# Column-strip matmuls in the convolution loop, with a new interleaving of the Vector engine's kernel-generation and step-table work

A Trainium2 kernel in raw Bass, reviewed for correctness before it was run.

## The reference

~~~python
import numpy as np
import jax
import jax.numpy as jnp
def _softmax(x, axis=-1):
    return jax.nn.softmax(x, axis=axis)
def _gelu(x):
    return jax.nn.gelu(x, approximate=True)
def _silu(x):
    return jax.nn.silu(x)
def _sigmoid(x):
    return jax.nn.sigmoid(x)
def _layernorm(x, axis=-1, eps=1e-05):
    m = jnp.mean(x, axis=axis, keepdims=True)
    v = jnp.var(x, axis=axis, keepdims=True)
    return (x - m) / jnp.sqrt(v + eps)
def _scatter_add(tgt, idx, src, axis=0):
    return tgt.at[idx].add(src)
def _segment_sum(src, seg, n):
    return jax.ops.segment_sum(src, seg, n)
kernel_name = 'mk_cond_resid_d4_seqx_r4_9d0153'
def setup_inputs(seed: int=0):
    np.random.seed(seed)
    _w = jnp.asarray
    def _rec_inputs():
        import jax
        import jax.numpy as jnp
        _rk = jax.random.key(seed)
        x = -0.0003929 + 0.9999 * jax.random.normal(jax.random.fold_in(_rk, 1), (32, 64, 1024), jnp.float32)
        _lenS = 64 - jax.random.randint(jax.random.fold_in(_rk, 7), (32,), 0, max(1, 64 // 4) + 1, jnp.int32)
        _lenS2 = 64 - jax.random.randint(jax.random.fold_in(_rk, 8), (32,), 0, max(1, 64 // 4) + 1, jnp.int32)
        itok_B_78_3631 = jax.random.randint(jax.random.fold_in(_rk, 11), (32,), 78, 908, jnp.int32)
        itok_B_0_15 = jax.random.randint(jax.random.fold_in(_rk, 12), (32,), 0, 16, jnp.int32)
        itok_B_1_14 = jax.random.randint(jax.random.fold_in(_rk, 13), (32,), 1, 15, jnp.int32)
        itok_B_2_6 = jax.random.randint(jax.random.fold_in(_rk, 14), (32,), 2, 7, jnp.int32)
        return (x, itok_B_78_3631, itok_B_0_15, itok_B_1_14, itok_B_2_6)
    x, itok_B_78_3631, itok_B_0_15, itok_B_1_14, itok_B_2_6 = _rec_inputs()
    def _L0_cond_setup():
        import math
        import jax, jax.numpy as jnp
        import numpy as np
        B, H, N, L = (16, 64, 64, 1024)
        DT_MIN, DT_MAX = (0.001, 0.1)
        def _get_kernel(log_dt, C, log_A_real, A_imag, length):
            dt = jnp.exp(log_dt)
            Cc = C[..., 0] + 1j * C[..., 1]
            A = -jnp.exp(log_A_real) + 1j * A_imag
            dtA = A * dt[:, None]
            Ct = Cc * (jnp.exp(dtA) - 1.0) / A
            P = dtA[:, :, None] * jnp.arange(length, dtype=jnp.float32)
            K = 2.0 * jnp.einsum('hn,hnl->hl', Ct, jnp.exp(P)).real
            return K
        key = jax.random.key(seed)
        ks = jax.random.split(key, 5)
        u = jax.random.normal(ks[0], (B, H, L), dtype=jnp.float32)
        log_dt = jax.random.uniform(ks[1], (H,), dtype=jnp.float32) * (math.log(DT_MAX) - math.log(DT_MIN)) + math.log(DT_MIN)
        C = jax.random.normal(ks[2], (H, N, 2), dtype=jnp.float32)
        log_A_real = jnp.log(0.5 * jnp.ones((H, N), dtype=jnp.float32))
        A_imag = math.pi * jnp.broadcast_to(jnp.arange(N, dtype=jnp.float32), (H, N))
        D = jax.random.normal(ks[3], (H,), dtype=jnp.float32)
        length = jax.random.randint(ks[4], (B,), 1, L + 1, dtype=jnp.int32)
        return {'u': u, 'log_dt': log_dt, 'C': C, 'log_A_real': log_A_real, 'A_imag': A_imag, 'D': D, 'length': length}
    _L0_cond_all = _L0_cond_setup()
    _L0_cond_in = {k: v for k, v in _L0_cond_all.items() if k in ('log_dt', 'C', 'log_A_real', 'A_imag', 'D')}
    del _L0_cond_all
    def _L1_cond_setup():
        import jax, jax.numpy as jnp
        import numpy as np
        MAX_LORAS = 16
        IN, OUT = (1024, 1024)
        B, S = (8, 512)
        key = jax.random.key(seed)
        k1, k2, k3 = jax.random.split(key, 3)
        x = jax.random.normal(k1, (B, S, IN), dtype=jnp.float32)
        adapter_ids = jax.random.randint(k2, (B,), 0, MAX_LORAS)
        weight = jax.random.normal(k3, (MAX_LORAS, OUT, IN), dtype=jnp.float32) * 0.02
        return {'x': x, 'adapter_ids': adapter_ids, 'weight': weight}
    _L1_cond_all = _L1_cond_setup()
    _L1_cond_in = {k: v for k, v in _L1_cond_all.items() if k in ('weight',)}
    del _L1_cond_all
    def _L2_cond_setup():
        import jax, jax.numpy as jnp
        import numpy as np
        B, S, D_IN = (8, 512, 1024)
        A, D_OUT = (16, 1024)
        key = jax.random.key(seed)
        k1, k2, k3 = jax.random.split(key, 3)
        x = jax.random.normal(k1, (B, S, D_IN), dtype=jnp.float32)
        weight = jax.random.normal(k2, (A, D_OUT, D_IN), dtype=jnp.float32) * 0.02
        adapter_ids = jax.random.randint(k3, (B,), 0, A, dtype=jnp.int64)
        return {'x': x, 'weight': weight, 'adapter_ids': adapter_ids}
    _L2_cond_all = _L2_cond_setup()
    _L2_cond_in = {k: v for k, v in _L2_cond_all.items() if k in ('weight',)}
    del _L2_cond_all
    def _L3_cond_setup():
        import jax, jax.numpy as jnp
        import numpy as np
        B, N, H, F = (4, 128, 1024, 2752)
        L, R, RANK = (1, 16, 16)
        SCALE = 0.5
        key = jax.random.key(seed)
        ks = jax.random.split(key, 12)
        nrm = lambda k, shape, fan: jax.random.normal(k, shape, jnp.float32) * fan ** (-0.5)
        inp = {'x': jax.random.normal(ks[0], (B, N, H), jnp.float32), 'W_gate': nrm(ks[1], (F, H), H), 'W_up': nrm(ks[2], (F, H), H), 'W_down': nrm(ks[3], (H, F), F), 'A_gate': nrm(ks[4], (L, R, RANK, H), H), 'B_gate': nrm(ks[5], (L, R, F, RANK), RANK), 'A_up': nrm(ks[6], (L, R, RANK, H), H), 'B_up': nrm(ks[7], (L, R, F, RANK), RANK), 'A_down': nrm(ks[8], (L, R, RANK, F), F), 'B_down': nrm(ks[9], (L, R, H, RANK), RANK), 'lora_indices': jax.random.randint(ks[10], (B,), 0, R), 'layer_idx': 0}
        return inp
    _L3_cond_all = _L3_cond_setup()
    _L3_cond_in = {k: v for k, v in _L3_cond_all.items() if k in ('W_gate', 'W_up', 'W_down', 'A_gate', 'B_gate', 'A_up', 'B_up', 'A_down', 'B_down')}
    del _L3_cond_all
    return {'x': x, 'itok_B_78_3631': itok_B_78_3631, 'itok_B_0_15': itok_B_0_15, 'itok_B_1_14': itok_B_1_14, 'itok_B_2_6': itok_B_2_6, 'L0_cond_log_dt': _L0_cond_in['log_dt'], 'L0_cond_C': _L0_cond_in['C'], 'L0_cond_log_A_real': _L0_cond_in['log_A_real'], 'L0_cond_A_imag': _L0_cond_in['A_imag'], 'L0_cond_D': _L0_cond_in['D'], 'L1_cond_weight': _L1_cond_in['weight'], 'L2_cond_weight': _L2_cond_in['weight'], 'L3_cond_W_gate': _L3_cond_in['W_gate'], 'L3_cond_W_up': _L3_cond_in['W_up'], 'L3_cond_W_down': _L3_cond_in['W_down'], 'L3_cond_A_gate': _L3_cond_in['A_gate'], 'L3_cond_B_gate': _L3_cond_in['B_gate'], 'L3_cond_A_up': _L3_cond_in['A_up'], 'L3_cond_B_up': _L3_cond_in['B_up'], 'L3_cond_A_down': _L3_cond_in['A_down'], 'L3_cond_B_down': _L3_cond_in['B_down']}
def reference(x, itok_B_78_3631, itok_B_0_15, itok_B_1_14, itok_B_2_6, L0_cond_log_dt, L0_cond_C, L0_cond_log_A_real, L0_cond_A_imag, L0_cond_D, L1_cond_weight, L2_cond_weight, L3_cond_W_gate, L3_cond_W_up, L3_cond_W_down, L3_cond_A_gate, L3_cond_B_gate, L3_cond_A_up, L3_cond_B_up, L3_cond_A_down, L3_cond_B_down):
    import jax
    import jax.numpy as jnp
    def _L0_cond_ref(u, log_dt, C, log_A_real, A_imag, D, length):
        import math
        import jax, jax.numpy as jnp
        import numpy as np
        B, H, N, L = (16, 64, 64, 1024)
        DT_MIN, DT_MAX = (0.001, 0.1)
        def _get_kernel(log_dt, C, log_A_real, A_imag, length):
            dt = jnp.exp(log_dt)
            Cc = C[..., 0] + 1j * C[..., 1]
            A = -jnp.exp(log_A_real) + 1j * A_imag
            dtA = A * dt[:, None]
            Ct = Cc * (jnp.exp(dtA) - 1.0) / A
            P = dtA[:, :, None] * jnp.arange(length, dtype=jnp.float32)
            K = 2.0 * jnp.einsum('hn,hnl->hl', Ct, jnp.exp(P)).real
            return K
        Bq, Hq, Lq = u.shape
        K = _get_kernel(log_dt, C, log_A_real, A_imag, Lq)
        n = 2 * Lq
        kf = jnp.fft.rfft(K, n=n)
        uf = jnp.fft.rfft(u, n=n)
        y = jnp.fft.irfft(uf * kf[None], n=n)[..., :Lq]
        y = y + u * D[:, None]
        mask = (jnp.arange(Lq)[None, :] < length[:, None]).astype(u.dtype)
        return y * mask[:, None, :]
    def _L1_cond_ref(x, adapter_ids, weight):
        import jax, jax.numpy as jnp
        import numpy as np
        MAX_LORAS = 16
        IN, OUT = (1024, 1024)
        B, S = (8, 512)
        w = weight[adapter_ids]
        return jnp.einsum('bsi,boi->bso', x, w)
    def _L2_cond_ref(x, weight, adapter_ids):
        import jax, jax.numpy as jnp
        import numpy as np
        B, S, D_IN = (8, 512, 1024)
        A, D_OUT = (16, 1024)
        w = weight[adapter_ids]
        return jnp.einsum('bij,bkj->bik', x, w)
    def _L3_cond_ref(x, W_gate, W_up, W_down, A_gate, B_gate, A_up, B_up, A_down, B_down, lora_indices, layer_idx):
        import jax, jax.numpy as jnp
        import numpy as np
        B, N, H, F = (4, 128, 1024, 2752)
        L, R, RANK = (1, 16, 16)
        SCALE = 0.5
        def lora_add(base, inp, A, B):
            Ab = A[layer_idx][lora_indices]
            Bb = B[layer_idx][lora_indices]
            t = jnp.einsum('bri,bni->bnr', Ab, inp)
            return base + jnp.einsum('bor,bnr->bno', Bb, t) * SCALE
        gate = lora_add(jnp.einsum('bnh,fh->bnf', x, W_gate), x, A_gate, B_gate)
        up = lora_add(jnp.einsum('bnh,fh->bnf', x, W_up), x, A_up, B_up)
        act = jax.nn.silu(gate) * up
        down = lora_add(jnp.einsum('bnf,hf->bnh', act, W_down), act, A_down, B_down)
        return down
    x = x + _L0_cond_ref(x, L0_cond_log_dt, L0_cond_C, L0_cond_log_A_real, L0_cond_A_imag, L0_cond_D, itok_B_78_3631)
    x = x + _L1_cond_ref(x, itok_B_0_15, L1_cond_weight)
    x = x + _L2_cond_ref(x, L2_cond_weight, itok_B_1_14)
    x = x + _L3_cond_ref(x, L3_cond_W_gate, L3_cond_W_up, L3_cond_W_down, L3_cond_A_gate, L3_cond_B_gate, L3_cond_A_up, L3_cond_B_up, L3_cond_A_down, L3_cond_B_down, itok_B_2_6, 0)
    return x
_drawn_inputs = setup_inputs
def setup_inputs(seed=0):
    import zlib
    import numpy as np
    out = dict(_drawn_inputs(seed))
    spreads = {'L0_cond_log_A_real': (-0.6931471824645996, 0.2)}
    factors = {}
    for name, (base, spread) in spreads.items():
        noise = np.random.default_rng([zlib.crc32(name.encode()), seed]).standard_normal(out[name].shape)
        drawn = base * np.exp(spread * noise) if base else spread * noise
        out[name] = jnp.asarray(drawn.astype(out[name].dtype))
    for name, factor in factors.items():
        out[name] = (out[name] * factor).astype(out[name].dtype)
    return out
~~~

## The kernel before

This version passed the check below.

Parts that the change does not touch are left out, as marked.

~~~python
import math
from contextlib import ExitStack
import concourse.bass as bass
from concourse import mybir
F32 = mybir.dt.float32
F32R = mybir.dt.float32r
I32 = mybir.dt.int32
ALU = mybir.AluOpType
ACT = mybir.ActivationFunctionType
P = 128
B, H, L = 32, 64, 1024
LT = L // P
ROWS = B * H
NS = 64
KB = 32
KPAD = P + L
CH = 8
NCHUNK = H // CH
AHEAD = 2
TG = 2
RING = 4
PAIRS = CH // TG
assert PAIRS == RING == 4
WC = 4
WK = LT // 2
WN = L // 2
NPICK = 16
STEPS = (B + NPICK) // 2
SPARE = 3
assert STEPS <= B
FF = 2752
FT = -(-FF // P)
HALF = FF % P
TILE = 512
NTILE = ROWS // TILE
TB = TILE // H
R = 16
NST = 2
SEQ = B // NST
GR = 4
GS = SEQ // GR
GC = GS * H
KH = LT // 2
OPS_AT = 32768
ROWS_AT = OPS_AT + (18 * TILE + TILE) * 4
SPLIT = 8
GATHERED = SEQ * 3 * 16
TURN = 4
LAST_BANKS = (3, 4, 5)
STRIPS = 4
SW = P // STRIPS
CHUNK_LINKS = 11
assert HALF == P // 2 and ROWS_AT == (B + SPARE) * LT * H * 4
A11, S2, A12, S1, S3, A22, S4 = range(7)
B11, T2, B21, T1, T3, T4, B22 = range(7)
K0, K1 = S3, S4
HI = [6, 0, 8, 1, 12, 10, 4]
LO = [7, 3, 9, 2, 13, 11, 5]
CHUNK_HI = [6, 8, 0, 2]
CHUNK_LO = [7, 9, 1, 3]
P1, P6, P2, L11, P5, P7, P4, L21, L22, P3, L12 = range(1, 12)
USED = (P1, P6, P2, P5, P7, P4, P3)
V_U2, V_G0, V_SILU0, V_U4, V_U3, V_UP1, V_UP0, V_ACT0, V_RANK1, V_G1, V_SILU1, V_ACT1 = range(1, 13)
BANK_A, BANK_B, BANK_C, BANK_D, BANK_E, BANK_F, BANK_AD = range(7)
RANK_BANK = (1, 2)
PLACE_BANK, PLACE_REST = (6, 1), (4, 0)
SPANS = ((0, 3 * H), (5 * H, 8 * H), (2 * H, 6 * H))
TERMS_AT = (0, 4 * H, 7 * H)
TERMS = 11 * H
WHOLE_SPANS = ((0, 4 * H), (4 * H, 8 * H), (2 * H, 6 * H))
RANK_ROWS = (((0, 0, 48), (48, 0, 48), (96, 0, 32)),
             ((0, 80, 48), (48, 80, 48), (96, 96, 32)),
             ((0, 48, 32), (32, 48, 32), (64, 32, 64)))
RANK_LOADS = 16 * sum(len(pieces) for pieces in RANK_ROWS)
CHOSEN = (((0, 0, 48), (48, 64, 48), (96, 0, 32)),
          ((0, 16, 48), (48, 80, 48), (96, 32, 32)),
          ((0, 48, 16), (16, 0, 16), (32, 112, 16), (48, 64, 16), (64, 32, 32), (96, 0, 32)))
assert GC == 4 * H and 2 * GC == TILE and TERMS_AT[2] + GC == TERMS
GROUPS = 5
DOWN = ("d1", "d5", "l11", "d2", "d6", "l21", "d4", "d7", "l12", "d3", "l22")
SIDES = {p: GROUPS if p[0] == "d" else 2 for p in DOWN}
ROWS_OF = {p: GROUPS if p[0] == "d" else 1 for p in DOWN}
SIDE_AT = {p: sum(SIDES[q] for q in DOWN[:i]) for i, p in enumerate(DOWN)}
ROW_AT = {p: sum(ROWS_OF[q] for q in DOWN[:i]) for i, p in enumerate(DOWN)}
NSIDE, NROW = sum(SIDES.values()), sum(ROWS_OF.values())
PANELS = [(p, g) for p in DOWN for g in range(SIDES[p])]
ROW_END = [SIDE_AT[p] + (g if p[0] == "d" else 1) for p in DOWN for g in range(ROWS_OF[p])]
SIDE_FROM = {"d1": (0, 0), "d5": (1, 0), "d6": (0, 0), "d2": (0, 1), "d7": (1, 1), "d4": (1, 1), "d3": (0, 1)}
ROW_FROM = {"d1": (0, 0), "d5": (0, 0), "d6": (1, 1), "d2": (0, 1), "d7": (0, 0), "d4": (0, 1), "d3": (1, 1)}
QUARTER = {"l11": (0, 0), "l12": (0, 1), "l21": (1, 0), "l22": (1, 1)}
SUMMED_SIDE = ("d5", "d6", "d7", "d3")
SUMMED_ROW = ("d5", "d6", "d4", "d7")
RAWS = 3
BANKS = {"d1": 0, "d5": 4, "d2": 0, "l11": 0, "d6": 4, "d4": 0, "l21": 0, "d7": 4, "d3": 0, "l12": 0, "l22": 4}
NSUM, NTAKE = 4 * GROUPS, 14
AFTER_SHORT = tuple(SIDE_AT[p] for p in ("d2", "d4", "d3"))
def at_step(st, u, e):
# ... lines 98 to 100 left out
def strips_done(st, u):
    return u * STRIPS + st * FT * STRIPS
def sides(st, n):
    return st * NSIDE + n
# ... lines 105 to 114 left out
PI = float.fromhex("0x1.921fb4p+1")
TWO_PI = 2 * math.pi
# ... lines 117 to 120 left out
MAGIC = 1.5 * 2 ** 23
def build(nc, ins, out):
    with ExitStack() as ctx:
        sem = lambda name: ctx.enter_context(nc.semaphore(name))
        def sb(stack, name, shape, dt=F32):
            return stack.enter_context(nc.sbuf_tensor(name, shape, dt))
        kpad = nc.dram_tensor("kpad", [H, KPAD], F32).ap()
        xs = nc.dram_tensor("kept_rows", [P, B, LT, H], F32).ap()
        acts = nc.dram_tensor("kept_acts", [NST, 2, FT, P, TILE], F32).ap()
        lora_a = nc.dram_tensor("picked_a", [NST, GR, P, 2, GS, LT * R], F32).ap()
        lora_ad = nc.dram_tensor("picked_ad", [NST, P, SEQ, FT, R], F32).ap()
        lora_b = nc.dram_tensor("picked_b", [NST, FT, P, 2, 2 * P], F32).ap()
        lora_bd = nc.dram_tensor("picked_bd", [NST, 2, 2, HALF, LT, P], F32).ap()
        Xs = ExitStack()
        X = sb(Xs, "X", [P, B + SPARE, LT, H])
        region = nc.sbuf_base
        REGION = 100 * 1024
        with ExitStack() as s:
            toep = sb(s, "toep", [P, RING, TG, L])
            u = sb(s, "u", [P, RING, TG, LT, B])
            urev = sb(s, "urev", [P, RING, TG, LT, B])
            par = sb(s, "par", [P, 5, H])
            drow = sb(s, "drow", [1, H])
# ... lines 144 to 181 left out
        with ExitStack() as s:
# ... lines 183 to 190 left out
            W = sb(s, "W", [P, WC, WK, WN])
# ... lines 192 to 216 left out
        with placed(OPS_AT) as s:
# ... lines 218 to 221 left out
            assert nc.sbuf_base == floor + ROWS_AT
            rows = [sb(s, f"rows{k}", [P, KH, TILE], F32R) for k in range(14)]
            raw = sb(s, "raw", [P, 4, TILE])
            tmp = sb(s, "tmp", [P, 6, TILE])
# ... lines 226 to 279 left out
        ps = ctx.enter_context(nc.psum_tensor("ps", [P, 8, 512], F32))
# ... lines 281 to 385 left out
        KBANK = 6
# ... lines 387 to 389 left out
        def _(sp):
# ... lines 391 to 399 left out
            def load_toeplitz(g, i):
                base = kpad[bass.ds(g * TG, TG), 1:1 + L]
                src = bass.AP(tensor=base.tensor, offset=base.offset, ap=[[1, P], [KPAD, TG], [1, L]])
                sp.dma_start(toep[:, i], src).then_inc(toep_in[i], 16)
            def load_first_toeplitz():
                for e in range(TG):
                    base = kpad[e:e + 1, 1:1 + L]
                    src = bass.AP(tensor=base.tensor, offset=base.offset, ap=[[1, P], [KPAD, 1], [1, L]])
                    sp.dma_start(toep[:, 0, e:e + 1], src).then_inc(first_toep if e == 0 else toep_in[0], 16)
            def reload(c, k):
                q = c * PAIRS + k
                sp.wait_ge(conv_done, q - (RING - 1))
                if k == PAIRS:
                    sp.wait_ge(k_out, c * 16 + 32)
                load_toeplitz(q, k % RING)
                sp.wait_ge(x1_done, q - (RING - 1))
                load_inputs(q, k % RING)
            for q in range(RING):
# ... lines 418 to 435 left out
            for layer, w in enumerate((ins["w1"], ins["w2"])):
                count = sp.value_load(counts[layer:layer + 1, 0:1], min_val=B // 2, max_val=STEPS)
                with sp.Fori(1 - layer, count) as it:
                    pick = sp.value_load(table[layer:layer + 1, 0, bass.ds(it, 1)],
                                         min_val=0, max_val=NPICK - 1)
                    for c in range(WC):
                        sp.wait_ge(w_lo, (it + before) * WC + (c + 1))
                        sp.dma_start(W[:, c], w[bass.ds(pick, 1), c].rearrange("a p i o -> (a p) i o")
                                     ).then_inc(w_in[c], 16)
# ... lines 445 to 463 left out
            def first_loads():
# ... lines 465 to 469 left out
                group(1)
                sp.wait_ge(w_lo, before * WC + 3)
                load_last()
                group(2)
# ... lines 474 to 503 left out
            def store_acts(st, u):
                rows = HALF if isinstance(u, int) and u == 0 else P
                for j, (act_, ready) in enumerate(((s0, V_ACT0), (s1, V_ACT1))):
                    sp.wait_ge(evict, emptied(st, u, ready))
                    sp.dma_start(acts[st, j, bass.ds(u, 1), 0:rows].rearrange("a p w -> (a p) w"),
                                 act_[0:rows]).then_inc(act_out, 16)
            def next_ranks(st, u):
                sp.wait_ge(lt_lo, u + (st * FT + 1))
# ... lines 512 to 769 left out
        def _(act):
# ... lines 771 to 823 left out
            act.wait_ge(table_ready, 1)
            act.wait_ge(k_out, NCHUNK * 16)
            base = 0
            for layer in range(2):
# ... lines 828 to 860 left out
            def operand_hi(i, src):
                copy(rows[HI[i]][:], src).then_inc(bop_hi, 1)
            def rows_hi_of(i, j, half):
                copy(by_rows(rows[HI[i]][:]), rows_in(0, j, half)).then_inc(bop_hi, 1)
            def blocks_hi_of(i, j, half):
                for k in range(KH):
# ... lines 867 to 1035 left out
            def first_carry(st):
                act.wait_ge(evict, emptied(st, FT - 1, V_ACT1))
                act.wait_ge(act_out, acts_out(st, FT))
                act.wait_ge(panel_done, sides(st, SIDE_AT["d5"]))
                copy(carry, ps[:, 0:4]).then_inc(carried, 1)
            def new_rows_hi(n):
                if n == 25:
# ... lines 1043 to 1134 left out
        def _(dve):
            V = nc.vector
            linked = [0]
            def link(ins, before=0):
                linked[0] += 1
                ins.then_inc(dve_link, 1)
                dve.wait_ge(dve_link, before + linked[0])
            def round_turns(t, before=0):
                link(V.tensor_scalar(t, t, MAGIC, -MAGIC, ALU.add, ALU.add), before)
            def expm1_of(x, n, r, q, two):
# ... lines 1145 to 1152 left out
                link(V.tensor_scalar(two, n, 127.0, float(2 ** 23), ALU.add, ALU.mult))
            def tt(out_, a, b, op, before=0):
                link(V.tensor_tensor(out=out_, in0=a, in1=b, op=op), before)
            V.memset(tick[:, 0:1], 0.0).then_inc(conv_free, RING)
            V.memset(tick[:, 1:2], 0.0).then_inc(w_lo, WC)
            link(V.memset(ex[:], 0.0))
# ... lines 1159 to 1176 left out
            all_k = kk[:].unsqueeze(1).to_broadcast([P, CH, 2 * KB])
            def phases(c, before=0):
                V.tensor_tensor(out=mag[:], in0=over_k(dta[:, 0], c, 2 * KB), in1=all_k,
                                op=ALU.mult).then_inc(mag_arg, 1)
# ... lines 1181 to 1183 left out
                for i, part in enumerate((TWO_PI_1, TWO_PI_2)):
                    link(V.scalar_tensor_tensor(out=red[:], in0=turn[:], scalar=-part,
                                                in1=ang[:] if i == 0 else red[:],
                                                op0=ALU.mult, op1=ALU.add), before)
            def quarter_turns(c, before=0):
                link(V.tensor_scalar(red[:], red[:], quarter[:, 1:2], PI, ALU.add, ALU.min), before)
                link(V.tensor_scalar(red[:], red[:], -PI, None, ALU.max), before)
# ... lines 1191 to 1194 left out
                V.tensor_scalar(red2[:], red2[:], PI, -PI, ALU.min, ALU.max).then_inc(sin_arg, 1)
            def powers(c, before=0):
                dve.wait_ge(exp_done, c + 1)
                dve.wait_ge(sin_done, c * 2 + 2)
# ... lines 1199 to 1204 left out
                V.tensor_tensor(out=sin1[:, :, KB:2 * KB], in0=sin1[:, :, KB:2 * KB],
                                in1=over_k(ct[:, 0], c, KB), op=ALU.mult)
                tt(sin2[:], sin2[:], over_k(ct[:, 1], c, KB), ALU.mult, before)
                V.tensor_tensor(out=ge[:, :, KB:2 * KB], in0=sin1[:, :, KB:2 * KB], in1=sin2[:],
                                op=ALU.add).then_inc(ge_ready, 1)
            def add_d(c):
                dve.wait_ge(k_copied, c + 1)
                V.tensor_tensor(out=ksb[0:1, :, 0:1], in0=ksb[0:1, :, 0:1],
                                in1=drow[0:1, bass.ds(c * CH, CH)].unsqueeze(2), op=ALU.add).then_inc(k_ready, 1)
            def add_conv(c, i):
                q = c * PAIRS + i
                dve.wait_ge(conv_done, q + 1)
                mi = masked[:, i % 2].rearrange("p e l b -> p e (l b)")
                V.tensor_tensor(out=mi, in0=bank(i % RING).rearrange("p (e w) -> p e w", e=2),
                                in1=lmask[:].rearrange("p l b -> p (l b)").unsqueeze(1)
                                .to_broadcast([P, 2, LT * B]), op=ALU.mult).then_inc(conv_free, 1)
                dve.wait_ge(conv_free, q + (RING + 1))
                V.tensor_tensor(out=X[:, 0:B].rearrange("p b l h -> p h l b")[:, bass.ds(c * CH + 2 * i, 2)],
                                in0=masked[:, i % 2], in1=u[:, i % RING],
                                op=ALU.add).then_inc(x1_done, 1)
            factors = [0]
# ... lines 1226 to 1236 left out
            one = ebi[:].bitcast(F32)
            half, whole = ex[:, 10:12], ex[:, 4:6]
            x, twice = dta[:, 0], lambda a: a.to_broadcast([P, 2, H])
            cr, ci = par[:, 3:4], par[:, 4:5]
# ... lines 1241 to 1246 left out
            turns_done()
            turn_op(V.tensor_scalar(whole, half, 1 / TWO_PI, None, ALU.mult))
            factors_done()
            factor_op(V.tensor_scalar(n, n, MAGIC, -MAGIC, ALU.add, ALU.add))
# ... lines 1251 to 1254 left out
            turns_done()
            turn_op(V.tensor_scalar(whole, whole, MAGIC, -MAGIC, ALU.add, ALU.add))
            factors_done()
            factor_op(V.scalar_tensor_tensor(out=r, in0=n, scalar=-LN2_1, in1=x, op0=ALU.mult, op1=ALU.add))
            turns_done()
            turn_op(V.scalar_tensor_tensor(out=ex[:, 8:10], in0=whole, scalar=-TWO_PI_1, in1=half,
                                           op0=ALU.mult, op1=ALU.add))
            factors_done()
            factor_op(V.scalar_tensor_tensor(out=r, in0=n, scalar=-LN2_2, in1=r, op0=ALU.mult, op1=ALU.add))
            turns_done()
            turn_op(V.scalar_tensor_tensor(out=ex[:, 8:10], in0=whole, scalar=-TWO_PI_2, in1=ex[:, 8:10],
                                           op0=ALU.mult, op1=ALU.add))
            factors_done()
# ... lines 1268 to 1338 left out
            factors_done()
            powers(0)
            dve.wait_ge(drow_in, 16)
            add_d(0)
            phases(1)
            quarter_turns(1)
            powers(1)
            dve.wait_ge(length_in, 16)
            link(V.tensor_copy(lenf[:], leni[:]))
            tt(lmask[:], lenf[:].unsqueeze(1).to_broadcast([P, LT, B]),
               lpos[:].unsqueeze(2).to_broadcast([P, LT, B]), ALU.is_gt)
            over_b = lambda a, n: a.unsqueeze(1).to_broadcast([2, n, B])
            of_b = lambda a: a.unsqueeze(2).to_broadcast([2, B, B])
            pick, rank, floor, odd, even, step = (pk[:, i] for i in range(6))
            def rank_sequences():
                dve.wait_ge(ids_in, 16)
                dve.wait_ge(consts, 16)
                link(V.tensor_copy(pick, picki[:]))
                tt(pair[:], of_b(pick), over_b(pick, B), ALU.is_equal)
                tt(pair[:], pair[:], tri[:], ALU.mult)
                link(V.reduce_sum(rank, pair[:], axis=mybir.AxisListType.X))
                link(V.tensor_scalar(floor, rank, 0.5, -0.25, ALU.mult, ALU.add))
                round_turns(floor)
            def number_steps():
                link(V.scalar_tensor_tensor(out=odd, in0=floor, scalar=-2.0, in1=rank, op0=ALU.mult, op1=ALU.add))
                link(V.tensor_scalar(even, odd, -1.0, 1.0, ALU.mult, ALU.add))
                tt(pair[:], of_b(pick), over_b(pick, B), ALU.is_gt)
                tt(pair[:], pair[:], over_b(even, B), ALU.mult)
                link(V.reduce_sum(step, pair[:], axis=mybir.AxisListType.X))
                tt(step, step, floor, ALU.add)
            def count_steps():
                link(V.reduce_max(found[:, 0, 0:1], step, axis=mybir.AxisListType.X))
                link(V.tensor_scalar_add(found[:, 0, 0:1], found[:, 0, 0:1], 1.0))
                link(V.tensor_copy(counts[:], found[:, 0, 0:1]))
                tt(hit[1][:], over_b(step, STEPS), steps[:].unsqueeze(2).to_broadcast([2, STEPS, B]), ALU.is_equal)
                tt(hit[0][:], hit[1][:], over_b(even, STEPS), ALU.mult)
                tt(hit[1][:], hit[1][:], over_b(odd, STEPS), ALU.mult)
            def find_members():
                for k in range(2):
                    link(V.reduce_sum(found[:, k], hit[k][:], axis=mybir.AxisListType.X))
                tt(pair[:, 0:STEPS], hit[0][:], over_b(pick, STEPS), ALU.mult)
                link(V.reduce_sum(found[:, 2], pair[:, 0:STEPS], axis=mybir.AxisListType.X))
            def place_members():
                for k in range(2):
                    tt(hit[k][:], hit[k][:], over_b(seqs[:], STEPS), ALU.mult)
                    link(V.reduce_sum(found[:, 3 + k], hit[k][:], axis=mybir.AxisListType.X))
                link(V.tensor_scalar(found[:, 0:2], found[:, 0:2], -1.0, 1.0, ALU.mult, ALU.add))
                tt(found[:, 0:2], found[:, 0:2], spare[:], ALU.mult)
                tt(found[:, 3:5], found[:, 3:5], found[:, 0:2], ALU.add)
                V.tensor_copy(table[:], found[:, 2:5]).then_inc(table_ready, 1)
            add_d(1)
            setup_links = linked[0]
            def one_group(c, before=0):
                add_conv(c, 0)
                phases(c + AHEAD, before)
                add_conv(c, 1)
                quarter_turns(c + AHEAD, before)
                add_conv(c, 2)
                powers(c + AHEAD, before)
                add_conv(c, 3)
                add_d(c + AHEAD)
            LOOPED = 2
            with dve.Fori(0, LOOPED) as c:
                linked[0] = setup_links
                one_group(c, c * CHUNK_LINKS)
                assert linked[0] - setup_links == CHUNK_LINKS
            linked[0] = setup_links + LOOPED * CHUNK_LINKS
            rank_sequences()
            stages = [number_steps, count_steps, find_members, place_members]
            for c in range(LOOPED, NCHUNK - AHEAD):
                one_group(c)
                stages[c - LOOPED]()
            for i in range(PAIRS):
                add_conv(NCHUNK - 2, i)
            dve.wait_ge(table_ready, 1)
            V.memset(tick[:, 2:3], 0.0).then_inc(chunk_done, WC)
            V.memset(tick[:, 7:8], 0.0).then_inc(turned, 1)
            V.memset(tick[:, 5:6], 0.0).then_inc(rows_cut, 2)
            V.memset(tick[:, 4:5], 0.0).then_inc(prod_copied, 3)
            def cut_chunk(g, c):
                dve.wait_ge(w_hi, g * WC + (c + 1))
                V.tensor_tensor(out=wl[c][:], in0=W[:, c], in1=wh[c][:].bitcast(F32),
                                op=ALU.subtract).then_inc(w_lo, 1)
            def places(s, at):
                return [dve.value_load(table[at:at + 1, 1 + k, bass.ds(s, 1)],
                                       min_val=0, max_val=B + SPARE - 1) for k in range(2)]
            count = dve.value_load(counts[0:1, 0:1], min_val=B // 2, max_val=STEPS)
            both = places(0, 0)
            cut_chunk(0, 0)
            add_conv(NCHUNK - 1, 0)
            cut_chunk(0, 1)
            for i in range(1, PAIRS - 1):
                add_conv(NCHUNK - 1, i)
            def add_last_conv():
                i = PAIRS - 1
                chan = (NCHUNK - 1) * CH + 2 * i
                for n, (e, first, end) in enumerate(((0, 0, LT), (1, 0, WK), (1, WK, LT))):
                    if first:
                        dve.wait_ge(conv_done, H // TG)
                    else:
                        dve.wait_ge(last_parts, n + 1)
                    done = ps[:, LAST_BANKS[n], 0:LT * B].rearrange("p (l b) -> p l b", l=LT)[:, first:end]
                    V.tensor_tensor(out=masked[:, i % 2, e, first:end], in0=done, in1=lmask[:, first:end],
                                    op=ALU.mult).then_inc(part_masked, 1)
                    dve.wait_ge(part_masked, n + 1)
                    V.tensor_tensor(out=X[:, 0:B].rearrange("p b l h -> p h l b")[:, chan + e, first:end],
                                    in0=masked[:, i % 2, e, first:end], in1=u[:, i % RING, e, first:end],
                                    op=ALU.add).then_inc(x1_done if first else early_rows, 1)
            add_last_conv()
            dve.wait_ge(x1_done, H // TG)
            dve.wait_ge(early_rows, 2)
            V.memset(tick[:, 3:4], 0.0).then_inc(step_added, 2)
            def step_rows_lo(both, g, half):
                lts = slice(half * WK, (half + 1) * WK)
                for k, seq in enumerate(both):
                    dve.wait_ge(rows_hi, g * 4 + (2 * half + k + 1))
                    mine = slice(k * H, (k + 1) * H)
                    V.tensor_tensor(out=rl[:, lts, mine],
                                    in0=X[:, bass.ds(seq, 1), lts].rearrange("p a l h -> p (a l) h"),
                                    in1=rh[:, lts, mine].bitcast(F32), op=ALU.subtract).then_inc(rows_cut, 1)
            def turned_rows(seq, k, at, n):
                rows = X[:, bass.ds(seq, 1), at * WK:(at + n) * WK].rearrange("p a l h -> p (a l) h")
                return V.tensor_tensor(out=rows, in0=ps[:, TURN + at:TURN + at + n].rearrange(
                    "p c (l w) -> p (c l) w", w=2 * H)[:, :, k * H:(k + 1) * H], in1=rows, op=ALU.add)
            def add_step(s, g):
                for k, seq in enumerate(places(s, layer)):
# ... lines 1465 to 1519 left out
            def rows_lo_of(i, j, half, count):
                dve.wait_ge(bop_hi, count)
                sub(by_rows(rows[LO[i]][:]), rows_in(j, half), by_rows(rows[HI[i]][:]).bitcast(F32)).then_inc(bop_lo, 1)
            def block_lo_of(i, j, half, k, count):
                dve.wait_ge(bop_hi, count)
                b0 = j * TB
                one = lambda place: rows[place][:, k].rearrange("p (b h) -> p b h", h=H)
                sub(one(LO[i]), X[:, b0:b0 + TB, half * KH + k], one(HI[i]).bitcast(F32)).then_inc(bop_lo, 1)
            def operand_lo(i, src, count):
                dve.wait_ge(bop_hi, count)
                sub(rows[LO[i]][:], src, rows[HI[i]][:].bitcast(F32)).then_inc(bop_lo, 1)
            def group_lo_of(g):
                dve.wait_ge(ap_hi, 2 * g + 2)
# ... lines 1533 to 1556 left out
            def ranks_lo(st, u):
                dve.wait_ge(lt_hi, u + (st * FT + 1))
                ends, rest = slice(96, P), slice(HALF, P)
                sub(lt[ends, 0:2], lraw[ends, 0:2], lt[ends, 0:2].bitcast(F32))
                sub(lt[rest, 2], lraw[rest, 2], lt[rest, 2].bitcast(F32)).then_inc(lt_lo, 1)
            def add_weights(st, u):
# ... lines 1563 to 1749 left out
            def take(st, p, half, j, blocks=range(4)):
                o0, n = blocks[0], len(blocks)
                base = BANKS[p] + o0
                rows = resid[j][:, :, 4 * half + o0:4 * half + o0 + n]
                add(rows, ps[:, base:base + n].rearrange("p o (b h) -> p b o h", h=H), rows).then_inc(taken, 1)
            def add_carry(st, p, ready):
                dve.wait_ge(carried, 3 * st + ready)
                add(carry, ps[:, BANKS[p]:BANKS[p] + 4], carry).then_inc(carried, 1)
            def take_carry(st, ready, half, j):
                dve.wait_ge(carried, 3 * st + ready)
                rows = resid[j][:, :, 4 * half:4 * half + 4]
                add(rows, carry.rearrange("p o (b h) -> p b o h", h=H), rows).then_inc(taken, 1)
            def take_product(st, n):
                if n == 9:
# ... lines 1764 to 1800 left out
            def take_first_half(st):
                dve.wait_ge(panel_done, sides(st, SIDE_AT["l22"]))
                dve.wait_ge(taken, st * NTAKE + 7)
                base = BANKS["d3"]
                rows = resid[1][:, :, 0:2]
                add(rows, ps[:, base:base + 2].rearrange("p o (b h) -> p b o h", h=H), rows).then_inc(half_taken, 1)
            def take_last(st):
                dve.wait_ge(taken, st * NTAKE + 9)
# ... lines 1809 to 1867 left out
            def down_ranks(st):
                blocks = mask[HALF:P, 0:GC]
                dve.wait_ge(ad_done, strips_done(st, FT))
                for j in range(2):
                    for g in range(2):
                        cols = slice(g * GC, (g + 1) * GC)
                        ins_ = mul(tmp[HALF:P, j, cols], ps[g * HALF:(g + 1) * HALF, BANK_AD + j, cols], blocks)
                    ins_.then_inc(td_part, 1)
            dve.wait_ge(w_lo, base * WC + WC)
# ... lines 1877 to 1894 left out
            for st in range(NST):
# ... lines 1896 to 1914 left out
                    unit(st, one)
                last_unit(st)
                for n in range(2, NSIDE):
                    whole = n < NSIDE - 1 and n + 1 not in AFTER_SHORT
                    if whole:
                        add_side(st, n + 1)
                    if st == NST - 1 and n == NSIDE - 1:
                        take_first_half(st)
                    panel_lo(st, n)
                    if whole:
                        add_row(st, n + 1)
                    if n + 2 in AFTER_SHORT:
                        add_side(st, n + 2)
                        add_row(st, n + 2)
                    if n == 3:
                        down_ranks(st)
                    take_product(st, n)
                    if st == 0:
                        new_rows_lo(n)
                if st == 0:
                    last_rows_lo()
                else:
                    take_last(st)
        @block.tensor
        def _(pe):
            mm = nc.tensor.matmul
            def kernels(c):
                pe.wait_ge(ge_ready, c + 1)
                if not isinstance(c, int) or c > 0:
                    pe.wait_ge(k_copied, c)
                for h in range(CH):
                    last = mm(ps[0:KB, KBANK, h * KB:(h + 1) * KB], lhsT=ge[:, h, KB:2 * KB],
                              rhs=ge[:, h, 0:KB], start=True, stop=True)
                last.then_inc(kmm_done, 1)
            def convolve(c, i, first=False):
                pe.wait_ge(u_in[i % RING], (c * (PAIRS // RING) + (i // RING + 1)) * 32)
                if first:
                    pe.wait_ge(first_toep, 16)
                else:
                    pe.wait_ge(toep_in[i % RING], (c * (PAIRS // RING) + (i // RING + 1)) * 16)
                pe.wait_ge(conv_free, c * PAIRS + (i + 1))
                for e in range(TG):
                    if first and e == 1:
                        pe.wait_ge(toep_in[0], 16)
                    rows = urev[:, i % RING, e].rearrange("p l b -> p (l b)")
                    for d in range(LT):
                        n = (LT - d) * B
                        last = mm(ps[:, i % RING, (e + 1) * LT * B - n:(e + 1) * LT * B],
                                  lhsT=toep[:, i % RING, e, d * P:(d + 1) * P], rhs=rows[:, 0:n],
                                  start=d == 0, stop=d == LT - 1)
                last.then_inc(conv_done, 1)
            kernels(0)
            convolve(0, 0, first=True)
            kernels(1)
            for i in range(1, PAIRS):
                convolve(0, i)
            kernels(AHEAD)
            with pe.Fori(1, NCHUNK - AHEAD) as c:
                for i in range(PAIRS):
                    convolve(c, i)
                kernels(c + AHEAD)
            def convolve_last(c, i):
                pe.wait_ge(u_in[i % RING], (c * (PAIRS // RING) + (i // RING + 1)) * 32)
                pe.wait_ge(toep_in[i % RING], (c * (PAIRS // RING) + (i // RING + 1)) * 16)
                pe.wait_ge(conv_free, c * PAIRS + (i + 1))
                for n, (e, first, end) in enumerate(((0, 0, LT), (1, 0, WK), (1, WK, LT))):
                    rows = urev[:, i % RING, e].rearrange("p l b -> p (l b)")
                    to = ps[:, LAST_BANKS[n], 0:LT * B]
                    for d in range(end):
                        l = max(first, d)
                        last = mm(to[:, l * B:end * B], lhsT=toep[:, i % RING, e, d * P:(d + 1) * P],
                                  rhs=rows[:, (l - d) * B:(end - d) * B], start=d == 0, stop=d == end - 1)
                    last.then_inc(conv_done if first else last_parts, 1)
            for c in range(NCHUNK - AHEAD, NCHUNK):
                for i in range(PAIRS):
                    if c == NCHUNK - 1 and i == PAIRS - 1:
                        convolve_last(c, i)
                    else:
                        convolve(c, i)
            def chunk(g, c, blocks=range(WK)):
                half, o = c // 2, c % 2
                if blocks[0] == 0:
                    pe.wait_ge(w_lo, g * WC + (c + 1 + WC))
                for k in blocks:
                    at = half * WK + k
                    first, end = at == 0, at == LT - 1
                    mm(bank(o), lhsT=rh[:, at], rhs=wh[c][:, k], start=first, stop=False)
                    mm(bank(o), lhsT=rh[:, at], rhs=wl[c][:, k], start=False, stop=False)
                    last = mm(bank(o), lhsT=rl[:, at], rhs=wh[c][:, k], start=False, stop=end)
                if blocks[-1] == WK - 1:
                    last.then_inc(chunk_done, 1)
            def turn_half(o):
                for k in range(WK):
                    last = nc.tensor.transpose(ps[:, TURN + o, k * P:(k + 1) * P],
                                               prod[:, (o * WK + k) * P:(o * WK + k + 1) * P], ident[:])
                return last
# ... lines 2011 to 2015 left out
            def first_chunks():
                for o in range(2):
                    pe.wait_ge(w_hi, o + 1)
                    pe.wait_ge(rows_hi, 2)
                    for k in range(WK):
                        mm(bank(o), lhsT=rh[:, k], rhs=wh[o][:, k], start=k == 0, stop=False)
                for o in range(2):
                    pe.wait_ge(w_lo, WC + o + 1)
                    for k in range(WK):
                        mm(bank(o), lhsT=rh[:, k], rhs=wl[o][:, k], start=False, stop=False)
                    pe.wait_ge(rows_cut, 4)
                    for k in range(WK):
                        last = mm(bank(o), lhsT=rl[:, k], rhs=wh[o][:, k], start=False, stop=False)
                    last.then_inc(chunk_done, 1)
                pe.wait_ge(rows_cut, 6)
                chunk(0, 2)
                chunk(0, 3)
            def high_rows_chunk(g):
                pe.wait_ge(w_lo, g * WC + (1 + WC))
                pe.wait_ge(rows_hi, g * 4 + 2)
                for k in range(WK):
                    mm(bank(0), lhsT=rh[:, k], rhs=wh[0][:, k], start=k == 0, stop=False)
                    mm(bank(0), lhsT=rh[:, k], rhs=wl[0][:, k], start=False, stop=False)
                pe.wait_ge(rows_cut, g * 4 + 4)
                for k in range(WK):
                    last = mm(bank(0), lhsT=rl[:, k], rhs=wh[0][:, k], start=False, stop=False)
                last.then_inc(chunk_done, 1)
            def picked_step(g, first=False, last=False):
# ... lines 2044 to 2078 left out
            def three(to, wh, wl, mh, ml, start, stop):
                mm(to, lhsT=wh, rhs=mh, start=start, stop=False)
                mm(to, lhsT=wh, rhs=ml, start=False, stop=False)
                return mm(to, lhsT=wl, rhs=mh, start=False, stop=stop)
            def row_blocks(to, hi, lo, i, start=False, stop=False, some=range(KH)):
                for k in some:
                    cols = slice(k * P, (k + 1) * P)
                    last = three(to, hi[:, cols], lo[:, cols], rows[HI[i]][:, k], rows[LO[i]][:, k],
                                 start and k == 0, stop and k == KH - 1)
                return last
            def blocks(to, slot, i, start=False, stop=False):
                return row_blocks(to, oph[:, slot], opl[:, slot], i, start, stop)
            def rank_block(g, hi, lo, half, i, k, start=False, stop=False):
                cols = slice(g % 2 * GC, (g % 2 + 1) * GC)
                at = half * KH + k
                return three(ps[:, RANK_BANK[g // 2], cols], hi[:, at], lo[:, at], rows[HI[i]][:, k, cols],
                             rows[LO[i]][:, k, cols], start and g % 2 == 0, stop and g % 2 == 1)
            def project(st, g, half, operands):
                pe.wait_ge(ap_lo, st * 2 * GR + 2 * g + half + 1)
# ... lines 2098 to 2141 left out
            def place_ranks(st, j):
# ... lines 2143 to 2145 left out
                pe.wait_ge(tt_lo, st * 2 + j + 1)
                ends, rest = 3 * H, 6 * H
                for c in range(2):
                    src = thl[j][:, c]
                    mm(ps[:, PLACE_BANK[j] + c, 0:ends], lhsT=sel[0], rhs=src[:, SPANS[0][0]:SPANS[0][1]], start=True, stop=True)
                    mm(ps[:, PLACE_BANK[j] + c, ends:rest], lhsT=sel[1], rhs=src[:, SPANS[1][0]:SPANS[1][1]], start=True, stop=True)
                    last = mm(ps[:, PLACE_REST[j], c * GC:(c + 1) * GC], lhsT=sel[2], rhs=src[:, SPANS[2][0]:SPANS[2][1]],
# ... lines 2153 to 2308 left out
def kernel(**inputs):
# ... lines 2310 to 2351 left out
    ins = {k: nc.dram_tensor("in_" + k, v.shape, mybir.dt.from_np(v.dtype), kind="ExternalInput").ap()
           for k, v in arrays.items()}
    out = nc.dram_tensor("y", [NTILE, P, TB, LT, H], F32, kind="ExternalOutput").ap()
# ... lines 2355 to 2359 left out
~~~

## The change

The short Toeplitz blocks of each convolution pair, and the d=0 block of its second channel, are split into four 32-column strips, so that they occupy separate column groups of the PE array and load fewer weight columns each. The strips of the first channel end its group and those of the second begin its group, so strip work is contiguous and the pair still closes on a full-width matmul. On the Vector engine, the phase, quarter-turn and power stages for chunk `c + AHEAD` each move one slot earlier, so that ScalarE gets its arguments sooner. The step-table stages are spread later, with the last two between convolution evacuations of chunk 6.

~~~diff
--- before.py
+++ after.py
@@ -48,8 +48,9 @@
 TURN = 4
 LAST_BANKS = (3, 4, 5)
 STRIPS = 4
 SW = P // STRIPS
+PARTS = (((0, 1, 2, 3, 4), (5, 6, 7)), ((1, 2, 3, 4), (0, 5, 6, 7)))
 CHUNK_LINKS = 11
 assert HALF == P // 2 and ROWS_AT == (B + SPARE) * LT * H * 4
 A11, S2, A12, S1, S3, A22, S4 = range(7)
 B11, T2, B21, T1, T3, T4, B22 = range(7)
@@ -1388,14 +1389,14 @@
                 V.tensor_copy(table[:], found[:, 2:5]).then_inc(table_ready, 1)
             add_d(1)
             setup_links = linked[0]
             def one_group(c, before=0):
+                phases(c + AHEAD, before)
                 add_conv(c, 0)
-                phases(c + AHEAD, before)
+                quarter_turns(c + AHEAD, before)
                 add_conv(c, 1)
-                quarter_turns(c + AHEAD, before)
+                powers(c + AHEAD, before)
                 add_conv(c, 2)
-                powers(c + AHEAD, before)
                 add_conv(c, 3)
                 add_d(c + AHEAD)
             LOOPED = 2
             with dve.Fori(0, LOOPED) as c:
@@ -1403,13 +1404,19 @@
                 one_group(c, c * CHUNK_LINKS)
                 assert linked[0] - setup_links == CHUNK_LINKS
             linked[0] = setup_links + LOOPED * CHUNK_LINKS
             rank_sequences()
-            stages = [number_steps, count_steps, find_members, place_members]
             for c in range(LOOPED, NCHUNK - AHEAD):
                 one_group(c)
-                stages[c - LOOPED]()
-            for i in range(PAIRS):
+                if c == LOOPED + 1:
+                    number_steps()
+                if c == NCHUNK - AHEAD - 1:
+                    count_steps()
+            add_conv(NCHUNK - 2, 0)
+            find_members()
+            add_conv(NCHUNK - 2, 1)
+            place_members()
+            for i in range(2, PAIRS):
                 add_conv(NCHUNK - 2, i)
             dve.wait_ge(table_ready, 1)
             V.memset(tick[:, 2:3], 0.0).then_inc(chunk_done, WC)
             V.memset(tick[:, 7:8], 0.0).then_inc(turned, 1)
@@ -1956,13 +1963,22 @@
                 for e in range(TG):
                     if first and e == 1:
                         pe.wait_ge(toep_in[0], 16)
                     rows = urev[:, i % RING, e].rearrange("p l b -> p (l b)")
-                    for d in range(LT):
+                    whole, strips = PARTS[e]
+                    order = whole + strips if e == 0 else strips + whole
+                    for d in order:
                         n = (LT - d) * B
-                        last = mm(ps[:, i % RING, (e + 1) * LT * B - n:(e + 1) * LT * B],
-                                  lhsT=toep[:, i % RING, e, d * P:(d + 1) * P], rhs=rows[:, 0:n],
-                                  start=d == 0, stop=d == LT - 1)
+                        cols = slice((e + 1) * LT * B - n, (e + 1) * LT * B)
+                        begins, ends = d == order[0], d == order[-1]
+                        if d in whole:
+                            last = mm(ps[:, i % RING, cols], lhsT=toep[:, i % RING, e, d * P:(d + 1) * P],
+                                      rhs=rows[:, 0:n], start=begins, stop=ends)
+                            continue
+                        for t in range(STRIPS):
+                            mm(ps[t * SW:(t + 1) * SW, i % RING, cols],
+                               lhsT=toep[:, i % RING, e, d * P + t * SW:d * P + (t + 1) * SW],
+                               rhs=rows[:, 0:n], start=begins, stop=ends)
                 last.then_inc(conv_done, 1)
             kernels(0)
             convolve(0, 0, first=True)
             kernels(1)
~~~

## The check

The check is the build for the chip, then a run in the instruction-level simulator with its race detector on. The run must end, and the outputs must be finite and agree with the reference within bounds. The ways it can end:

A. it passes
B. a data race: two accesses to the same memory (SBUF, PSUM or DRAM) that nothing orders, a PSUM bank conflict among them
C. a semaphore race: a wait that different increments can meet, or an increment or clear that is not ordered with a wait and can change what the wait sees
D. deadlock or hang: instructions wait on each other for ever, whether the build finds the cycle, the simulator stops, or the run times out
E. NaN or inf turns up in an output or on the way
F. wrong values: finite, but they differ from the reference by more than the check allows
G. a read of memory that was never written or still holds another tile's data, or an access out of bounds
H. the build refuses the kernel: no space, an operand or instruction that the hardware rules do not allow, or a check of the builder such as low-precision accumulation
I. the chip stops the program with an error

## The review, before the run

**Strip accumulation in PSUM (least trusted).**
- For `e == 0` the order is 0..7, with d=0..4 whole and 5, 6, 7 in strips. For `e == 1` it is 0, 5, 6, 7 in strips, then 1, 2, 3, 4 whole.
- Both orders begin with d=0, where n = 8·32 = 256. The `start` write therefore covers every column of its half bank.
- In `e == 1` each of the four d=0 strips carries `start=begins` and writes one 32-partition quadrant. The Trainium skill's PSUM page says such a start clears bits for the whole bank but only in the quadrants written. All four quadrants are thus restarted once each, and no strip clears another's bits.
- The clear also removes the bits of the `e == 0` half. That group is finished, its data stay, and the old d=0 matmul did the same.
- The later whole matmuls find all bits set over their columns and add.
- The `stop` at d=7 in `e == 0` reaches all four quadrants. It covers only 32 columns, as it did before.

**Strip indices.** `d * P + t * SW` reaches at most 7·128 + 128 = 1024, the width of `toep`. Output partitions `t * SW` match the lhsT columns taken, and `rhs` and `cols` are as before. The products are the same and only the summation order changes. Starts at 0/32/64/96 are legal column tiles by the TensorE page. `SW` and `STRIPS` already existed, but the earlier strip matmuls are not shown, so an operand-rule refusal for fp32 at column 96 cannot be fully excluded.

**Completion.** `last` is set only by whole matmuls, and the final one is d=4 of `e == 1`. It uses every column group and follows every strip. `last.then_inc(conv_done, 1)` still fires once per pair. The TensorE page reports matmuls starting and ending in program order, so DVE reads and `toep`/`urev` reloads behind `conv_done` remain ordered. `conv_free` still guards the bank: it starts at 4 and gains one per `add_conv`, and PE waits for q+1.

**`phases(c + AHEAD)` before `add_conv(c, 0)`.** This could expose `mag`, `red`, `sin1`, `sin2` or `ge` to overwriting.
- `powers(c+1)` waited on `exp_done` and both `sin_done` counts, so ScalarE has read `mag`, `red` and `red2`.
- `add_d(c+1)` precedes and waits `k_copied >= c+2`. That implies `kernels(c+1)` has read `ge`, which in turn followed `ge_ready`.
- The removed `add_conv` wait was not the only ordering. Setup already runs `add_d(0)` then `phases(1)` back to back.

**`powers` one slot earlier.** The same `k_copied` wait covers `ge`. PE also places `kernels(c+1)` before `convolve(c, 1)`, even for c=0.

**Link counts.** `add_conv` and `add_d` use no link. The three linked stages keep their relative order, so 11 per trip and the assertion still hold.

**`masked` reuse.** Slots alternate by `i % 2`, and the multiply-to-add wait is inside `add_conv`. The old tail already had adjacent `add_conv` calls.

**Step table.** c runs over 2..5, so `number_steps` runs after 3 and `count_steps` after 5. `find_members` and `place_members` follow the first and second `add_conv` of chunk 6. Dependency order is kept and each stage runs once. `pk`, `pair`, `hit` and `found` already survived intervening groups.

**Deadlock through `table_ready`.** It now comes after `add_conv(6, 1)`, q=25. `reload` for q=25 needs `conv_done` and `x1_done` of 22, both reached in chunk 5. A cycle would need SP to wait for the table before that reload. Those lines are hidden, but the old signal came after q=23, so such a placement would be odd. ScalarE's visible `act.wait_ge(table_ready, 1)` comes after its chunk work, and PE needs no table for these convolutions.

**Numerics and uninitialised reads.** d=0 writes all 256 columns per channel in all quadrants, and fp32 reordering is negligible.

Chances: A 0.78, B 0.06, C 0.02, D 0.04, E 0.01, F 0.03, G 0.01, H 0.04, I 0.01.
Forecast: A.

## The result

The version passed the check.

## An earlier try

An earlier version of this change failed with a data race:

~~~text
RaceCondition: Single-core race (core 0)
READ(toep) without proper synchronization with prior op WRITE(toep) that updates toep_in0 to 16, but this READ only waited on toep_in0 >= 0. The prior op is SDMA packets on HWDGE queue of SP (qSPDynamicHW) engines 0,1,2,3,4,5,6,7,8,9,10,11,12,13,14,15 (#17 on engine 0).
Prior Instruction I-98 :  SP DMACopy out=[dt.float32@toep_set+1024:[[8192, 128], [1, 1024]]] in=[dt.float32@kpad_set+1153:[[1, 128], [1, 1024]]] queue=qSPDynamicHW mode=Copy oob_is_err=True cce_op=AluOpType.bypass single_packet=False ant_dge_precooked=True  update:S[toep_in0]+=16
Current Instruction I-7636 :  PE Matmult out=[dt.float32@ps_set+256:[[4096, 32], [1, 256]]] in=[dt.float32@urev_set+256:[[2048, 128], [1, 256]], dt.float32@toep_set+1024:[[8192, 128], [1, 32]]] start_tensor_calc=True stop_tensor_calc=False tile_size=(128, 32) tile_position=(0, 0) 
~~~

From that version to this one:

~~~diff
--- before.py
+++ after.py
@@ -1963,27 +1963,27 @@
                 for e in range(TG):
                     if first and e == 1:
                         pe.wait_ge(toep_in[0], 16)
                     rows = urev[:, i % RING, e].rearrange("p l b -> p (l b)")
                     whole, strips = PARTS[e]
                     order = whole + strips if e == 0 else strips + whole
                     for d in order:
                         n = (LT - d) * B
                         cols = slice((e + 1) * LT * B - n, (e + 1) * LT * B)
-                        first, end = d == order[0], d == order[-1]
+                        begins, ends = d == order[0], d == order[-1]
                         if d in whole:
                             last = mm(ps[:, i % RING, cols], lhsT=toep[:, i % RING, e, d * P:(d + 1) * P],
-                                      rhs=rows[:, 0:n], start=first, stop=end)
+                                      rhs=rows[:, 0:n], start=begins, stop=ends)
                             continue
                         for t in range(STRIPS):
                             mm(ps[t * SW:(t + 1) * SW, i % RING, cols],
                                lhsT=toep[:, i % RING, e, d * P + t * SW:d * P + (t + 1) * SW],
-                               rhs=rows[:, 0:n], start=first, stop=end)
+                               rhs=rows[:, 0:n], start=begins, stop=ends)
                 last.then_inc(conv_done, 1)
             kernels(0)
             convolve(0, 0, first=True)
             kernels(1)
             for i in range(1, PAIRS):
                 convolve(0, i)
             kernels(AHEAD)
             with pe.Fori(1, NCHUNK - AHEAD) as c:
                 for i in range(PAIRS):
~~~

## Which parts matter

Each of these was run through the same check:

- the change without its part at lines 1392 to 1397 (from `add_conv(c, 0)`) of the kernel before: passed the check
- the change without its part at lines 1960 to 1964 (from `for d in range(LT):`) of the kernel before: passed the check

## Why

**The first pair's second channel load.** This is the one place that a failing run pins down. `load_first_toeplitz` fills ring slot 0 with two DMAs: the one for `e == 0` raises `first_toep`, the one for `e == 1` raises `toep_in[0]`. In `convolve(0, 0, first=True)` the PE waits for `first_toep` up front. Only `if first and e == 1: pe.wait_ge(toep_in[0], 16)` orders the second channel's reads behind its DMA.

The earlier try wrote `first, end = d == order[0], d == order[-1]` inside the `d` loop, which rebinds the parameter `first`. After `e == 0` the last `d` is 7, `order[0]` is 0, so `first` is False. The test for `e == 1` then fails and no wait is emitted.

The tool text matches this. The write goes to `toep_set+1024` from `kpad_set+1153`, which is row 1 plus one column, since `KPAD` is 1152: the `e == 1` load. The read is a 32-column matmul into `ps_set+256` with `start_tensor_calc=True`, which is the first d=0 strip of `e == 1`, and it "only waited on toep_in0 >= 0". Between the two versions the printed diff only renames the pair to `begins, ends`, and this version passed.

**Accumulation over strips.** In `e == 1` the four d=0 strips each carry `start=begins` and each writes one 32-partition quadrant. By the Trainium skill's PSUM page, a start clears the written-bits of the bank only in the quadrants written, so each strip restarts its own quadrant and leaves the other three alone. In this order these starts are not what keeps old sums out. The `start` of the full-width d=0 matmul of `e == 0` has already cleared the bits of the whole bank in all four quadrants, and nothing has written columns 256 to 511 since, so by the same rule they are still clear there.

A start also clears the bits of the other channel's half. This is harmless because `for e in range(TG)` is the outer loop and `e == 0` is finished by then. Mixing the two channels' matmuls would break a partial sum (not run).

**Completion.** The strips do not assign `last`. For `e == 1`, `order` is `strips + whole`, so `last` is the d=4 matmul, the final one of the pair. With `whole + strips` for both channels, `last.then_inc(conv_done, 1)` would sit on d=4 with 16 strip matmuls still behind it, and `add_conv` could read too early (not run).

**Vector order.** `phases(c + AHEAD)` now follows `add_d(c + 1)` without an `add_conv` between them. `powers(c + 1)` has waited on `exp_done` and `sin_done`, and `add_d(c + 1)` waits on `k_copied` at c + 2. The stages with links keep their order, so the `CHUNK_LINKS` assertion holds.

**What the runs decide.** The version with the old `one_group` order passed, and so did the version with the old `d` loop. Neither part needs the other.

**What they leave open.** The move of `number_steps` through `place_members` was not run alone. Its safety rests on the whole version's pass and on the kept order of the four stages. The ScalarE and SP lines on the other side of several semaphores are left out above. No timing is shown, so whether the strips or the new order save time is not settled.

## On a chip

By the Trainium skill's TensorE page, matmuls in different column tiles can overlap but finish in program order, and the PSUM page says different column tiles may write the same bank on disjoint partitions; on these rests the single `conv_done` increment. No chip run is shown, so the overlap and its gain remain unmeasured here.

## The review in hindsight

The forecast was right. The deciding steps were the quadrant count for the d=0 strips of `e == 1` and the finding that `last` is the d=4 whole matmul; both stand.

There is one real gap. The review ordered reloads behind `conv_done`, that is, reads before the next write. It did not trace the first load into its first read. The line `if first and e == 1:` and its wait on `toep_in[0]` appear nowhere in it, although they stand just above the changed loop. Nor did it ask whether a name assigned in the new loop body hides the parameter `first`. In this version the names are `begins, ends`, so the omission cost nothing. In the earlier try that very collision was the fault, and this review's list of checks would have passed over it.

Its worry that a strip at column 96 might be refused is closed by the pass.

## What to carry to other kernels

When a change adds names inside a loop body of a kernel builder, check each against the parameters and flags that the same function still tests on later trips. A rebound Python flag can drop a wait without any visible edit to the wait, and the earlier try shows the race that follows. When a matmul is split into column strips, check, quadrant by quadrant, that the written-bits of the strip's columns are clear or restarted when its group opens, that no start falls inside another group still open in that bank and quadrant, and that the completion increment sits on the last matmul issued.
